# A change to a kernel

A Trainium2 kernel in raw Bass. Each change is traced through the code before it is run; then its result is given, and at the end why.

## The kernel

This version passes the check below. Parts that the changes do not touch are left out, as marked.

~~~python
from contextlib import ExitStack, contextmanager
import concourse.bass as bass
from concourse import mybir
F32 = mybir.dt.float32
F16 = mybir.dt.float16
BF16 = mybir.dt.bfloat16
U32 = mybir.dt.uint32
ALU = mybir.AluOpType
ACT = mybir.ActivationFunctionType
AX = mybir.AxisListType
P = 128
B, NQ, NCTX, D = 2, 512, 1024, 256
T = B * NQ
TT = T // P
QT = NQ // P
KC = D // P
BANK = 512
EPS = 1e-5
# ... lines 19 to 24 stand in the diff
HALF_GRID = 6291456.0
TIE_DOWN = 1.0 - 2.0 ** -23
class Signal:
    def __init__(self, sem):
        self.sem = sem
        self.base = 0
    def at(self, n):
        return self.base + n
    def close(self, n):
        self.base += n
class Chain:
    def __init__(self, sem):
        self.sem = sem
        self.count = 0
        self.offset = None
    def step(self, eng, ins):
        ins.then_inc(self.sem, 1)
        self.count += 1
        eng.wait_ge(self.sem, self.count if self.offset is None else self.offset + self.count)
    @contextmanager
    def loop(self, i, steps, trips):
        before = self.count
# ... lines 47 to 51 left out
class Machine:
    def __init__(self, nc, ctx):
        self.nc = nc
        self.ctx = ctx
# ... lines 56 to 61 stand in the diff
        self.low_done = signal("low_done")
        self.evacuated = signal("evacuated")
        self.variance = signal("variance")
        self.deviation = signal("deviation")
# ... lines 66 to 84 left out
        self.down_done = signal("down_done")
        self.w12_loaded = signal("w12_loaded")
        self.w3_loaded = signal("w3_loaded")
        self.w12_high = signal("w12_high")
# ... lines 89 to 94 stand in the diff
        ahead = (self.evacuated, self.down_done, self.w12_low, self.w3_low, self.products,
                 self.weighted, self.low_done, self.high_done, self.scores, self.probs, self.finished,
                 self.maxed, self.drawn, self.turned, self.row_copied, self.negated)
        with nc.Block(no_gpsimd_drain=True) as block:
            @block.sync
            def _(sp):
                for s in ahead:
                    sp.sem_inc(s.sem, 1)
        for s in ahead:
            s.close(1)
        self.psum = ctx.enter_context(nc.psum_tensor("psum", [P, 8, BANK], F32))
    def block(self):
        return self.nc.Block(no_gpsimd_drain=True)
# ... lines 108 to 111 left out
def load_split(m, items):
    with m.block() as block:
        @block.sync
        def _(sp):
            for staging, source, _, _ in items:
                sp.dma_start(staging, source).then_inc(m.loaded.sem, 16)
        @block.scalar
        def _(act):
            act.wait_ge(m.loaded.sem, m.loaded.at(16 * len(items)))
            for staging, _, high, _ in items:
                act.activation(high, staging, ACT.Copy).then_inc(m.high_done.sem, 1)
        @block.vector
        def _(dve):
            for n, (staging, _, high, low) in enumerate(items):
                dve.wait_ge(m.high_done.sem, m.high_done.at(n + 1))
                dve.tensor_tensor(low, staging, high, ALU.subtract)
# ... lines 128 to 130 left out
    def __init__(self, w, x, rows, n, finish, ones_row=None, bias_row=None):
        self.w, self.x, self.rows, self.n = w, x, rows, n
        self.finish = finish
        self.ones_row, self.bias_row = ones_row, bias_row
# ... lines 135 to 143 left out
def token_stage(m, tmp, src, dst, product=None, gamma=None, beta=None, after=None, ident=None,
# ... lines 145 to 147 left out
        step = m.vchain.step
# ... lines 149 to 251 left out
        def _(act):
            for t in range(TT):
                act.wait_ge(m.products.sem, m.products.at(t + 1))
                for a, b, rows, view in pieces(t):
                    ins = act.activation(high[0:rows, a:b, t * P:(t + 1) * P], view, ACT.Copy)
                ins.then_inc(m.high_done.sem, 1)
        @block.vector
        def _(dve):
            for t in range(TT):
                dve.wait_ge(m.high_done.sem, m.high_done.at(t + 1))
                for a, b, rows, view in pieces(t):
                    ins = dve.tensor_tensor(low[0:rows, a:b, t * P:(t + 1) * P], view,
                                            high[0:rows, a:b, t * P:(t + 1) * P], ALU.subtract)
                ins.then_inc(m.low_done.sem, 1)
# ... lines 266 to 268 left out
def project_transposed(m, w, x, out, n_out, n_tok, bias=None):
    groups = [(c, h) for c in range(n_out) for h in range(n_tok // BANK)]
    with m.block() as block:
# ... lines 272 to 283 left out
        def _(act):
            for g, (c, h) in enumerate(groups):
                act.wait_ge(m.products.sem, m.products.at(g + 1))
                dst = out[0][:, c, h * BANK:(h + 1) * BANK]
# ... lines 288 to 307 left out
def project_values(m, w, x, values, n_tiles, heads, dh, ones_row=None, bias_row=None):
    per_entry = n_tiles // B
    width = heads * dh
    with m.block() as block:
        @block.gpsimd
        def _(pool):
            m.pchain.step(pool, pool.memset(values[:, :, :, :, dh:dh + 1], 1.0))
# ... lines 315 to 328 left out
        def _(act):
            for t in range(n_tiles):
                act.wait_ge(m.products.sem, m.products.at(t + 1))
                act.activation(values[:, t // per_entry, :, t % per_entry, 0:dh],
                               m.psum[:, t % 8, 0:width].rearrange("p (h d) -> p h d", d=dh),
                               ACT.Copy).then_inc(m.high_done.sem, 1)
        @block.vector
        def _(dve):
            for t in range(n_tiles):
                dve.wait_ge(m.high_done.sem, m.high_done.at(t + 1))
                dve.tensor_tensor(values[:, t // per_entry, :, t % per_entry, dh + 1:2 * dh + 1],
                                  m.psum[:, t % 8, 0:width].rearrange("p (h d) -> p h d", d=dh),
                                  values[:, t // per_entry, :, t % per_entry, 0:dh],
                                  ALU.subtract).then_inc(m.low_done.sem, 1)
# ... lines 343 to 345 left out
def project_narrow_values(m, w, x, values, n_tiles, ones_row, bias_row):
    per_entry = n_tiles // B
    heads = PAIRS // B
    with m.block() as block:
        @block.gpsimd
        def _(pool):
            m.pchain.step(pool, pool.memset(values[:, :, :, HEAD_W:], 1.0))
        @block.tensor
        def _(pe):
            for t in range(n_tiles):
# ... lines 356 to 361 left out
                pe.matmul(out, ones_row, bias_row, start=False, stop=True).then_inc(m.products.sem, 1)
        @block.scalar
        def _(act):
            for t in range(n_tiles):
                act.wait_ge(m.products.sem, m.products.at(t + 1))
                first = (t // per_entry) * heads
                act.activation(values[:, first:first + heads, t % per_entry, 0:HEAD_W],
                               m.psum[:, t % 8, 0:D].rearrange("p (h d) -> p h d", d=HEAD_W),
                               ACT.Copy).then_inc(m.evacuated.sem, 1)
# ... lines 371 to 375 left out
        def _(pe):
            for t in range(TT):
                product.multiply(pe, m.psum[:, t, 0:product.n], t).then_inc(m.products.sem, 1)
        @block.vector
        def _(dve):
            for t in range(TT):
                dve.wait_ge(m.products.sem, m.products.at(t + 1))
                product.finish(dve, t, m.psum[:, t, 0:product.n])
    m.products.close(TT)
def store_heads(m, parts, order, scratch, n_tok):
    rows = parts[0].shape[1] * P
    with m.block() as block:
        @block.sync
        def _(sp):
            for place, s in enumerate(order):
                for b in range(B):
                    sp.dma_start(
                        scratch[b * rows:(b + 1) * rows, place, :].rearrange("(c p) q -> p c q", p=P),
# ... lines 394 to 400 stand in the diff
    halves = n_keys // BANK
    units = rounds * tiles
    scale = float(HEAD_W) ** -0.5
    bufs = 4
    body = bufs * tiles
# ... lines 406 to 408 left out
    loads = 3 + 2 * masked
# ... lines 410 to 415 left out
    with ExitStack() as mem:
        def sb(name, shape, dt):
            return mem.enter_context(nc.sbuf_tensor(f"{name}_{nc.next_id()}", shape, dt))
# ... lines 419 to 445 left out
        def pe_step(pe, base, base_round, k):
# ... lines 447 to 482 left out
            if k % tiles == 1 and has(base, k - tiles):
                r = k // tiles - 1
                pe.wait_ge(m.drawn.sem, m.drawn.at(base_round + (r + 1)))
                rows = base_round + (r + lag + 1)
                if not isinstance(rows, int) or rows <= rounds:
                    pe.wait_ge(m.row_copied.sem, m.row_copied.at(rows))
# ... lines 489 to 526 left out
        def dve_step(dve, base, base_round, k):
# ... lines 528 to 546 left out
            if k % tiles == 1 and has(base, k - tiles):
                r = k // tiles - 1
                dve.wait_ge(m.turned.sem, m.turned.at(base_round + (r + 1)))
                view = turned.rearrange("p (t h w) -> p t h w", t=QT, h=2)
                m.vchain.step(dve, dve.reciprocal(recip[:, :, :], view[:, :, :, HEAD_W]))
                first = (base_round + r) * 2
                dst = result[:, :, first:first + 2, :] if isinstance(first, int) else \
                    result[:, :, bass.ds(first, 2), :]
                dve.tensor_tensor(dst, view[:, :, :, 0:HEAD_W],
                                  recip[:, :, :].unsqueeze(3).to_broadcast([P, QT, 2, HEAD_W]),
                                  ALU.mult).then_inc(m.finished.sem, 1)
        def rest(eng, step):
            for k in range(start + loops * body, units + 2):
                whole = k // body
                step(eng, whole * body, whole * bufs, k - whole * body)
        with m.block() as block:
            @block.gpsimd
            def _(pool):
                m.pchain.step(pool, pool.memset(ones[:, :], 1.0))
# ... lines 566 to 571 stand in the diff
                sp.dma_start(q_buf[0:2 * stack, buf, :],
                             q_scr[bass.ds(first, 2 * HEAD_W), :, :].rearrange("f s q -> (f s) q"))\
                  .then_inc(sem, 16)
                for h in range(2):
                    sp.dma_start(k_buf[h * stack:(h + 1) * stack, buf, h, :],
                                 k_scr[bass.ds(first + h * HEAD_W, HEAD_W), :, :]
                                 .rearrange("f s q -> (f s) q")).then_inc(sem, 16)
                    if masked:
                        sp.dma_start(k_buf[mask_at:mask_at + 1, buf, h, :],
                                     mask_rows[bass.ds(r, 1), :]).then_inc(sem, 16)
            def load_values(sp, r, parity):
                per = 2 * tiles * V_COLS
                sp.dma_start(v_buf[:, parity, :, :, :].rearrange("p h t w -> p (h t w)"),
                             values[:, :, :, :].rearrange("p i t w -> p (i t w)")[:, bass.ds(r * per, per)])\
                  .then_inc(m.values_loaded[parity].sem, 16)
            def load_shift(sp, r, parity, buf):
                sp.wait_ge(m.row_copied.sem, m.row_copied.at(r + 1))
                for h in range(2):
                    row = shift_at + h
                    sp.dma_start(q_buf[row:row + 1, buf, :].rearrange("o (t q) -> o t q", t=QT),
                                 shift_row[h * QT:(h + 1) * QT, parity, :])\
                      .then_inc(m.shift_loaded[parity].sem, 16)
            @block.sync
            def _(sp):
                sp.wait_ge(m.ready.sem, m.ready.at(1))
# ... lines 597 to 607 stand in the diff
                        load_shift(sp, g * bufs + (r + 1), (r + 1) % 2, (r + 1) % bufs)
                        sp.wait_ge(m.scores.sem, m.scores.at(g * body + (r + 1) * tiles))
                        load_stack(sp, g * bufs + (r + bufs), r)
                        sp.wait_ge(m.weighted.sem, m.weighted.at(g * body + (r + 1) * tiles))
                        load_values(sp, g * bufs + (r + 2), r % 2)
                for r in range(rounds - bufs, rounds - 1):
                    load_shift(sp, r + 1, (r + 1) % 2, (r + 1) % bufs)
# ... lines 615 to 623 stand in the diff
                    for k in range(start, start + body):
                        pe_step(pe, g * body, g * bufs, k)
                rest(pe, pe_step)
            @block.scalar
            def _(act):
                for k in range(-lead, start):
                    act_step(act, 0, 0, k)
                with act.Fori(0, loops) as g:
                    for k in range(start, start + body):
                        act_step(act, g * body, g * bufs, k)
# ... lines 634 to 639 stand in the diff
                    for k in range(start, start + body):
# ... lines 641 to 647 stand in the diff
        signal.close(32 * (rounds // 2))
    for signal in m.values_loaded:
        signal.close(16 * (rounds // 2))
    for signal in (m.scores, m.probs, m.weighted):
        signal.close(units)
    for signal in (m.candidates, m.maxed):
        signal.close(2 * units)
    for signal in (m.negated, m.row_made, m.row_copied, m.drawn, m.turned, m.finished):
        signal.close(rounds)
def wide_attention(m, ident, q_scr, k_scr, values, result, n_keys, heads, dh):
# ... lines 658 to 664 left out
    rows = 2 * dh
    loads = 5
    with ExitStack() as mem:
        def sb(name, shape, dt):
            return mem.enter_context(nc.sbuf_tensor(f"{name}_{nc.next_id()}", shape, dt))
# ... lines 670 to 684 left out
        def pe_step(pe, base, k, pair):
            first = isinstance(base, int) and base + k
# ... lines 687 to 759 left out
        def dve_step(dve, base, k, pair):
            if not (isinstance(base, int) and base + k < 0):
                u = k
                for h in range(halves):
                    dve.wait_ge(m.high_done.sem, m.high_done.at(base * halves + (u * halves + h + 1)))
                    dve.tensor_tensor(pt_lo[:, u % 2, h * 4:(h + 1) * 4, :],
                                      turn_bank(u, h).rearrange("p (j q) -> p j q", q=P),
                                      pt_hi[:, u % 2, h * 4:(h + 1) * 4, :],
                                      ALU.subtract).then_inc(m.low_done.sem, 1)
            if not (isinstance(base, int) and base + k + 3 >= units):
# ... lines 770 to 774 left out
                dve.tensor_scalar(shift[:, u % 4:u % 4 + 1], neg_max[:, u % 4:u % 4 + 1], scale,
                                  LN_P_SCALE, ALU.mult, ALU.add).then_inc(m.maxima.sem, 1)
            if k % QT == 1 and not (isinstance(base, int) and base + k < QT):
                normalise(dve, base, k // QT - 1, pair)
        def normalise(dve, base, head, pair):
# ... lines 780 to 785 left out
            dst = result[:, :, i, :] if isinstance(i, int) else \
                result[:, :, bass.ds(i, 1), :].rearrange("p t o d -> p t (o d)")
            dve.tensor_tensor(dst, out[:, :, 0:dh], rb, ALU.mult).then_inc(m.finished.sem, 1)
        rounds = units // 8
        with m.block() as block:
            def load(sp, i, par):
                sem = m.operands[par].sem
                head = bass.ds(i * dh, dh)
                for s, at in ((0, 0), (1, 1)):
                    sp.dma_start(q_buf[at * dh:(at + 1) * dh, par, :], q_scr[head, s, :]).then_inc(sem, 16)
                for at in range(2):
                    sp.dma_start(k_buf[at * dh:(at + 1) * dh, par, :], k_scr[head, 0, :]).then_inc(sem, 16)
                sp.dma_start(kl_buf[0:dh, par, :], k_scr[head, 1, :]).then_inc(sem, 16)
# ... lines 799 to 840 left out
    for par in range(2):
        m.operands[par].close(16 * loads * (pairs // 2))
    m.scores.close(units)
    m.maxima.close(units)
    m.probs.close(units)
    m.probs_t.close(units * halves)
    m.high_done.close(units * halves)
# ... lines 848 to 875 stand in the diff
    with nc.sbuf_tensor("gelu_out", [P, 2, BANK], F32) as full, m.block() as block:
        @block.tensor
        def _(pe):
            for g, (c, h) in enumerate(groups):
# ... lines 880 to 896 left out
        def _(dve):
            for g, (c, h) in enumerate(groups):
# ... lines 899 to 901 left out
                dve.tensor_tensor(out[1][:, c, h * BANK:(h + 1) * BANK], full[:, g % 2, :], hi,
                                  ALU.subtract).then_inc(m.low_done.sem, 1)
# ... lines 904 to 906 left out
FFN_H = 704
FFN_BLOCKS = FFN_H // FP4_BLOCK
FFN_ROWS = [P] * (FFN_H // P) + [FFN_H % P]
MOE_H = 682
MOE_ROWS = [P] * (MOE_H // P) + [MOE_H % P]
MOE_CH = len(MOE_ROWS)
EXPERTS, TOP = 8, 4
SLOTS = EXPERTS + 1
def gate_up(m, x, wg, wu, hid):
    half = FFN_H // 2
    with m.nc.sbuf_tensor("silu_out", [P, 2, 2, half], F32) as silu, m.block() as block:
# ... lines 918 to 940 left out
        def _(dve):
            for t in range(TT):
                dve.wait_ge(m.act_ready.sem, m.act_ready.at(t + 1))
                dve.wait_ge(m.products.sem, m.products.at(2 * t + 2))
                dve.tensor_tensor(hid[:, t, :].rearrange("p (s q) -> p s q", s=2),
                                  m.psum[:, (t % 2) * 4 + 2:(t % 2) * 4 + 4, 0:half],
                                  silu[:, t % 2, :, :], ALU.mult).then_inc(m.low_done.sem, 1)
# ... lines 948 to 984 left out
            def _(act):
                act.wait_ge(m.ready.sem, m.ready.at(1))
                act.activation(gate[:, :, :], gate[:, :, :], ACT.Exp).then_inc(m.act_ready.sem, 1)
    m.ready.close(1)
    m.act_ready.close(1)
def mixture(m, x, w12_dram, w3_dram, weights, acc):
    nc = m.nc
    per = MOE_CH * 2
    with ExitStack() as mem:
        def sb(name, shape, dt):
            return mem.enter_context(nc.sbuf_tensor(name, shape, dt))
# ... lines 996 to 1006 left out
        full = MOE_H // P
        tail = MOE_ROWS[-1]
# ... lines 1009 to 1020 left out
        with m.block() as block:
# ... lines 1022 to 1088 left out
            def _(act):
                split_w12_high(act, 0)
                with act.Fori(0, last) as e:
                    act_expert(act, e, True)
                act_expert(act, last, False)
            def dve_expert(dve, e, more):
                for u in range(per):
                    half, c = divmod(u, MOE_CH)
# ... lines 1097 to 1106 left out
                    if u == 2:
# ... lines 1108 to 1110 left out
                        dve.tensor_tensor(w3_lo[:, 0:full, :], w3[:, 0:full, :], w3_hi[:, 0:full, :],
                                          ALU.subtract).then_inc(m.w3_low.sem, 1)
                if more:
                    split_w12_low(dve, e + 1)
                for t in range(TT):
# ... lines 1116 to 1119 left out
                    dve.scalar_tensor_tensor(acc[:, t, :], m.psum[:, 4 + t % 4, 0:D], w, acc[:, t, :],
                                             ALU.mult, ALU.add).then_inc(m.down_done.sem, 1)
            @block.vector
            def _(dve):
                m.vchain.step(dve, dve.memset(acc[:, :, :], 0.0))
                split_w12_low(dve, 0)
                with dve.Fori(0, last) as e, m.vchain.loop(e, 1, last):
                    dve_expert(dve, e, True)
                dve_expert(dve, last, False)
# ... lines 1129 to 1141 left out
def flamingo_gated_kernel(nc, a, out, stop=99):
    ctx = ExitStack()
    with ctx:
        m = Machine(nc, ctx)
        used = {}
        def sb(name, shape, dt, scope=ctx):
            used[name] = used.get(name, 0) + 1
            return scope.enter_context(nc.sbuf_tensor(f"{name}_{used[name]}", shape, dt))
        ident = sb("ident", [P, P], F32)
# ... lines 1151 to 1154 left out
        ones_row = sb("ones_row", [1, P], F32)
        fold = sb("fold", [P, 64], F32)
        tmp = {"stats": sb("stats", [P, TT, 6], F32), "mv": sb("mv", [P, TT, 2], F32),
               "rstd": sb("rstd", [P, TT], F32)}
        dram = lambda name, shape, dt: nc.dram_tensor(name, shape, dt, kind="Internal").ap()
        q0_scr = dram("q0_scr", (B * D, 3, NQ), F16)
        k0_scr = dram("k0_scr", (B * D, 3, NCTX), F16)
        k1_scr = dram("k1_scr", (B * D, 3, NQ), F16)
# ... lines 1163 to 1166 left out
        def gated(i):
            def finish(dve, t, view):
                return dve.scalar_tensor_tensor(res[:, t, :], view, tanh_g[:, i:i + 1], res[:, t, :],
                                                ALU.mult, ALU.add)
            return finish
        def add_residual(dve, t, view):
            return dve.tensor_tensor(z[:, t, :], view, z[:, t, :], ALU.add)
        def load_all(items, extra=None):
            with m.block() as block:
                @block.sync
                def _(sp):
                    for dst, src in items:
                        sp.dma_start(dst, src).then_inc(m.loaded.sem, 16)
                    sp.wait_ge(m.loaded.sem, m.loaded.at(16 * len(items)))
            m.loaded.close(16 * len(items))
        def row(name):
            return a[name].rearrange("(o n) -> o n", o=1)
        def everywhere(name):
            return row(name).to_broadcast([P, a[name].shape[0]])
        def weight(name):
            return a[name].rearrange("(c p) n -> p c n", p=P)
        def column(name):
            return a[name + "_columns"]
# ... lines 1190 to 1193 left out
            def _(act):
                act.activation(tanh_g[:, :], tanh_g[:, :], ACT.Tanh)
            @block.gpsimd
            def _(pool):
                m.pchain.step(pool, pool.memset(ones_row[:, :], 1.0))
                m.pchain.step(pool, pool.tensor_tensor(fold[:, :], ident[:, 0:64], ident[:, 64:P], ALU.add))
        x_views = tuple(v[:, :, :] for v in x_t)
        def norm_and_turn(**more):
            token_stage(m, tmp, res, z, ident=ident[:, :], x_t=x_views, **more)
        def pair_of(name, shape, scope):
            return tuple(sb(f"{name}_{s}", shape, F16, scope)[tuple([slice(None)] * len(shape))]
                         for s in ("hi", "lo"))
        def split_weights(names, kc, scope):
            outs = [pair_of(name, [P, kc, a[name].shape[1]], scope) for name in names]
            with ExitStack() as staging:
                items = []
                for name, (high, low) in zip(names, outs):
                    st = sb(f"{name}_f32", [P, kc, a[name].shape[1]], F32, staging)
                    items.append((st[:, :, :], weight(name), high, low))
# ... lines 1213 to 1222 stand in the diff
                qb = sb("qb", [P, KC], F32, scope)
                kb = sb("kb", [P, KC], F32, scope)
                vb = sb("vb", [1, D], F32, scope)
                mask = sb("mask", [P, B, NCTX], F32, scope)
                top = sb("mask_top", [P, B], F32, scope)
                mask_row = sb("mask_row", [1, B, NCTX], F16, scope)
# ... lines 1229 to 1237 left out
                with m.block() as block:
                    @block.vector
                    def _(dve):
# ... lines 1241 to 1254 left out
                        shape = [P, B, rounds, NCTX // P]
# ... lines 1256 to 1261 left out
                    def _(sp):
# ... lines 1263 to 1269 left out
                        sp.wait_ge(m.stored.sem, m.stored.at(16 * B))
                m.ready.close(1)
                m.stored.close(16 * B)
                q_t = pair_of("q_t", [P, KC, T], scope)
                k_t = pair_of("k_t", [P, KC, B * NCTX], scope)
                project_transposed(m, wq, x_views, q_t, KC, T, qb)
                project_transposed(m, wk, c_t, k_t, KC, B * NCTX, kb)
                project_narrow_values(m, wv, c_t, values, B * NCTX // P, ones_row[:, :], vb[:, :])
# ... lines 1278 to 1339 stand in the diff
                hid = sb("ffn_hid", [P, TT, FFN_H], F32, scope)
# ... lines 1341 to 1373 stand in the diff
                    @block.vector
# ... lines 1375 to 1402 stand in the diff
                    a_t = pair_of("a2_t", [P, 4, T], scope)
                    transpose_split(m, ident[:, :],
# ... lines 1405 to 1411 stand in the diff
        if stop > 6:
            with ExitStack() as scope:
                gate = sb("gate", [P, TT, EXPERTS], F32, scope)
                weights = sb("expert_weights", [P, SLOTS, TT], F32, scope)
                with ExitStack() as s:
# ... lines 1417 to 1428 left out
                    def _(dve):
                        for t in range(TT):
                            dve.scalar_tensor_tensor(res[:, t, :], acc[:, t, :], tanh_g[:, 3:4],
                                                     res[:, t, :], ALU.mult, ALU.add)
        with m.block() as block:
            @block.sync
            def _(sp):
                shown = res if stop in (4, 5, 6, 7, 99) else z
                sp.dma_start(out.rearrange("b (t p) d -> p (b t) d", p=P), shown[:, :, :])\
                  .then_inc(m.stored.sem, 16)
                sp.wait_ge(m.stored.sem, m.stored.at(16))
def turn_weight(m, ident, src, row_chunks, col_chunks, dst, col_sizes=None):
    sizes = col_sizes or [P] * col_chunks
    groups = [(c, r) for c in range(col_chunks) for r in range(0, len(row_chunks), 4)]
    with m.block() as block:
        def extent(c, r):
            rows = row_chunks[r:r + 4]
# ... lines 1446 to 1456 left out
        def _(act):
            for g, (c, r) in enumerate(groups):
                n, at, size = extent(c, r)
                act.wait_ge(m.products.sem, m.products.at(g + 1))
                act.activation(dst[0][0:n, c, at:at + size], m.psum[0:n, g % 8, 0:size],
                               ACT.Copy).then_inc(m.high_done.sem, 1)
        @block.vector
        def _(dve):
            for g, (c, r) in enumerate(groups):
                n, at, size = extent(c, r)
                dve.wait_ge(m.high_done.sem, m.high_done.at(g + 1))
                dve.tensor_tensor(dst[1][0:n, c, at:at + size], m.psum[0:n, g % 8, 0:size],
                                  dst[0][0:n, c, at:at + size], ALU.subtract).then_inc(m.low_done.sem, 1)
# ... lines 1470 to 1473 left out
def kernel(**inputs):
# ... lines 1475 to 1497 left out
    for name, v in laid.items():
        v = np.ascontiguousarray(v)
        feeds["in_" + name] = v
        aps[name] = nc.dram_tensor("in_" + name, v.shape, _mybir.dt.from_np(v.dtype),
                                   kind="ExternalInput").ap()
# ... lines 1503 to 1506 left out
~~~

## The check

Each version is built for the chip and then run in the instruction-level simulator with its race detector on. The run must end, and the outputs must be finite and agree with the reference within bounds. A version can fail by a data race, a semaphore race, a deadlock, NaN or inf, wrong values, a read of memory that it has not written, or a refusal by the build. The simulator fills memory that was never written with NaN and refuses most reads of bytes that still belong to an earlier tile.

## Change 1, to the kernel above

~~~diff
--- before.py
+++ after.py
@@ -19,6 +19,7 @@
 HEAD_W = 16
 PAIRS = B * D // HEAD_W
 V_COLS = 32
+ASIDE = 1024
 MASK_FLOOR = -60000.0
 LN_P_SCALE = 10 * 0.6931471805599453
 FP4_BLOCK = 16
@@ -56,6 +57,7 @@
         def signal(name):
             return Signal(ctx.enter_context(nc.semaphore(name)))
         self.loaded = signal("loaded")
+        self.constants = signal("constants")
         self.stored = signal("stored")
         self.products = signal("products")
         self.high_done = signal("high_done")
@@ -89,6 +91,9 @@
         self.w12_low = signal("w12_low")
         self.w3_high = signal("w3_high")
         self.w3_low = signal("w3_low")
+        self.staged = (signal("staged_even"), signal("staged_odd"))
+        self.scales = signal("scales")
+        self.raw_loaded = signal("raw_loaded")
         self.vchain = Chain(ctx.enter_context(nc.semaphore("vchain")))
         self.achain = Chain(ctx.enter_context(nc.semaphore("achain")))
         self.pchain = Chain(ctx.enter_context(nc.semaphore("pchain")))
@@ -394,7 +399,8 @@
                         parts[s][:, :, b * n_tok:(b + 1) * n_tok]).then_inc(m.stored.sem, 16)
             sp.wait_ge(m.stored.sem, m.stored.at(16 * B * len(order)))
     m.stored.close(16 * B * len(order))
-def narrow_attention(m, ident, fold, q_scr, k_scr, values, result, n_keys, mask_rows=None, mask_bias=None):
+def narrow_attention(m, ident, fold, q_scr, k_scr, values, result, n_keys, mask_rows=None, mask_bias=None,
+                     preload=(), aside=None, first_on_vector=None):
     nc = m.nc
     rounds = PAIRS // 2
     tiles = n_keys // P
@@ -566,6 +572,8 @@
                 m.pchain.step(pool, pool.memset(q_buf[mask_at:mask_at + 1, :, :], 1.0))
                 m.pchain.step(pool, pool.memset(k_buf[:, :, :, :], 0.0))
                 pool.sem_inc(m.ready.sem, 1)
+                if aside is not None:
+                    aside(pool)
             def load_stack(sp, r, buf):
                 sem = m.stack_loaded[buf].sem
                 first = r * 2 * HEAD_W
@@ -597,11 +605,13 @@
                 for h in range(2):
                     for buf in range(bufs):
                         sp.dma_start(k_buf[shift_at + h:shift_at + h + 1, buf, h, :], ones[:, :])\
-                          .then_inc(m.loaded.sem, 16)
+                          .then_inc(m.constants.sem, 16)
                 for r in range(bufs):
                     load_stack(sp, r, r)
                 for r in range(2):
                     load_values(sp, r, r)
+                for dst, source in preload:
+                    sp.dma_start(dst, source).then_inc(m.loaded.sem, 16)
                 load_shift(sp, 0, 0, 0)
                 with sp.Fori(0, rounds // bufs - 1) as g:
                     for r in range(bufs):
@@ -615,9 +625,10 @@
                     if r + 2 < rounds:
                         sp.wait_ge(m.weighted.sem, m.weighted.at((r + 1) * tiles))
                         load_values(sp, r + 2, r % 2)
+                sp.wait_ge(m.loaded.sem, m.loaded.at(len(preload) * 16))
             @block.tensor
             def _(pe):
-                pe.wait_ge(m.loaded.sem, m.loaded.at(2 * bufs * 16))
+                pe.wait_ge(m.constants.sem, m.constants.at(2 * bufs * 16))
                 for k in range(-lead, start):
                     pe_step(pe, 0, 0, k)
                 with pe.Fori(0, loops) as g:
@@ -634,6 +645,8 @@
                 rest(act, act_step)
             @block.vector
             def _(dve):
+                if first_on_vector is not None:
+                    first_on_vector(dve)
                 for k in range(-lead, start):
                     dve_step(dve, 0, 0, k)
                 with dve.Fori(0, loops) as g, m.vchain.loop(g, bufs, loops):
@@ -641,7 +654,8 @@
                         dve_step(dve, g * body, g * bufs, k)
                 rest(dve, dve_step)
     m.ready.close(1)
-    m.loaded.close(2 * bufs * 16)
+    m.loaded.close(len(preload) * 16)
+    m.constants.close(2 * bufs * 16)
     for signal in m.stack_loaded:
         signal.close(16 * loads * (rounds // bufs))
     for signal in m.shift_loaded:
@@ -848,28 +862,71 @@
     m.low_done.close(units * halves)
     m.weighted.close(units)
     m.finished.close(pairs + 1)
-def quantise(m, tmp, src, dst, n_blocks):
+def split_aside(m, pool, staging, pieces):
+    def load(n):
+        source, high, _ = pieces[n]
+        slot = staging[:, n % 2, 0:high.shape[1] * high.shape[2]]
+        pool.dma_start(slot.rearrange("p (c n) -> p c n", n=high.shape[2]), source)\
+            .then_inc(m.staged[n % 2].sem, 16)
+    for n in range(2):
+        load(n)
+    for n, (_, high, low) in enumerate(pieces):
+        full = staging[:, n % 2, 0:high.shape[1] * high.shape[2]]\
+            .rearrange("p (c n) -> p c n", n=high.shape[2])
+        pool.wait_ge(m.staged[n % 2].sem, m.staged[n % 2].at(16 * (n // 2 + 1)))
+        m.pchain.step(pool, pool.tensor_copy(high, full))
+        m.pchain.step(pool, pool.tensor_tensor(low, full, high, ALU.subtract))
+        if n + 2 < len(pieces):
+            load(n + 2)
+    for parity in range(2):
+        m.staged[parity].close(16 * len(pieces[parity::2]))
+def quantise(chain, tmp, src, dst, n_blocks):
     rows = src.shape[0]
     size = n_blocks * FP4_BLOCK
     amax, inv = tmp["amax"][0:rows, 0:n_blocks], tmp["inv"][0:rows, 0:n_blocks]
     xn, grid = (tmp["quant"][0:rows, j, 0:size] for j in range(2))
     def blocks(a):
         return a.rearrange("p (n b) -> p n b", b=FP4_BLOCK)
-    def program(dve):
-        step = m.vchain.step
+    def program(eng):
+        step = chain.step
         each = [rows, n_blocks, FP4_BLOCK]
-        step(dve, dve.tensor_reduce(amax, src, AX.X, ALU.max, apply_absolute_value=True))
-        step(dve, dve.tensor_scalar(amax, amax, 1.0 / 6.0, 1e-12, ALU.mult, ALU.max))
-        step(dve, dve.reciprocal(inv, amax))
-        step(dve, dve.tensor_scalar(inv, inv, TIE_DOWN, None, ALU.mult))
-        step(dve, dve.tensor_tensor(blocks(xn), src, inv.unsqueeze(2).to_broadcast(each), ALU.mult))
-        step(dve, dve.tensor_scalar(grid.bitcast(U32), xn.bitcast(U32), 0x7F800000, None,
+        step(eng, eng.tensor_reduce(amax, src, AX.X, ALU.max, apply_absolute_value=True))
+        step(eng, eng.tensor_scalar(amax, amax, 1.0 / 6.0, 1e-12, ALU.mult, ALU.max))
+        step(eng, eng.reciprocal(inv, amax))
+        step(eng, eng.tensor_scalar(inv, inv, TIE_DOWN, None, ALU.mult))
+        step(eng, eng.tensor_tensor(blocks(xn), src, inv.unsqueeze(2).to_broadcast(each), ALU.mult))
+        step(eng, eng.tensor_scalar(grid.bitcast(U32), xn.bitcast(U32), 0x7F800000, None,
                                     ALU.bitwise_and))
-        step(dve, dve.tensor_scalar(grid, grid, 1.0, HALF_GRID, ALU.max, ALU.mult))
-        step(dve, dve.tensor_tensor(xn, xn, grid, ALU.add))
-        step(dve, dve.tensor_tensor(xn, xn, grid, ALU.subtract))
-        return dve.tensor_tensor(dst, blocks(xn), amax.unsqueeze(2).to_broadcast(each), ALU.mult)
+        step(eng, eng.tensor_scalar(grid, grid, 1.0, HALF_GRID, ALU.max, ALU.mult))
+        step(eng, eng.tensor_tensor(xn, xn, grid, ALU.add))
+        step(eng, eng.tensor_tensor(xn, xn, grid, ALU.subtract))
+        return eng.tensor_tensor(dst, blocks(xn), amax.unsqueeze(2).to_broadcast(each), ALU.mult)
     return program
+def scales_of(m, dve, views, amax, inv):
+    m.vchain.step(dve, dve.memset(amax, 1.0))
+    for first, view in views:
+        m.vchain.step(dve, dve.tensor_reduce(amax[0:view.shape[0], first:first + view.shape[1]], view,
+                                             AX.X, ALU.max, apply_absolute_value=True))
+    m.vchain.step(dve, dve.tensor_scalar(amax, amax, 1.0 / 6.0, 1e-12, ALU.mult, ALU.max))
+    m.vchain.step(dve, dve.reciprocal(inv, amax))
+    dve.tensor_scalar(inv, inv, TIE_DOWN, None, ALU.mult).then_inc(m.scales.sem, 1)
+def quantise_by_comparing(m, pool, tmp, src, amax, inv):
+    rows, n_blocks = src.shape[0], src.shape[1]
+    size = n_blocks * FP4_BLOCK
+    xn, grid, high = (tmp[0:rows, j, 0:size].rearrange("p (n b) -> p n b", b=FP4_BLOCK)
+                      for j in range(3))
+    each = [rows, n_blocks, FP4_BLOCK]
+    def step(ins):
+        m.pchain.step(pool, ins)
+    step(pool.tensor_tensor(xn, src, inv.unsqueeze(2).to_broadcast(each), ALU.mult))
+    step(pool.tensor_tensor(grid, xn, xn, ALU.mult))
+    step(pool.tensor_scalar(high, grid, 16.0, 2.0 * HALF_GRID, ALU.is_ge, ALU.mult))
+    step(pool.tensor_scalar(grid, grid, 4.0, HALF_GRID, ALU.is_ge, ALU.mult))
+    step(pool.tensor_tensor(grid, grid, high, ALU.add))
+    step(pool.tensor_scalar(grid, grid, HALF_GRID, None, ALU.add))
+    step(pool.tensor_tensor(xn, xn, grid, ALU.add))
+    step(pool.tensor_tensor(xn, xn, grid, ALU.subtract))
+    step(pool.tensor_tensor(src, xn, amax.unsqueeze(2).to_broadcast(each), ALU.mult))
 def feed_forward_gelu(m, w, x, out, bias, n_out):
     groups = [(c, h) for c in range(n_out) for h in range(T // BANK)]
     nc = m.nc
@@ -1213,10 +1270,41 @@
                 load_split(m, items)
             return outs
         norm_and_turn()
+        later = {name: pair_of(name, [P, a[name].shape[0] // P, a[name].shape[1]], ctx)
+                 for name in ("L1_xattn_Wq", "L1_xattn_Wk", "L1_xattn_Wv", "L1_xattn_Wo")}
+        s_raw, s_l0 = ExitStack(), ExitStack()
+        wg = sb("wg", [P, 6, D], F32, s_raw)
+        wu = sb("wu", [P, 6, D], F32, s_raw)
+        wd = sb("wd", [P, KC, FFN_H], F32, s_raw)
+        first_used = ["L0_xattn_" + w for w in ("co_w", "sq_w", "sk_w", "sv_w", "so_w", "fi_w", "fo_w")]
+        for name in first_used:
+            later[name] = pair_of(name, [P, a[name].shape[0] // P, a[name].shape[1]], s_l0)
+        def pieces_of(name):
+            chunks, n = a[name].shape[0] // P, a[name].shape[1]
+            per = max(1, min(chunks, ASIDE // n))
+            high, low = later[name]
+            return [(weight(name)[:, c:c + per, :], high[:, c:c + per, :], low[:, c:c + per, :])
+                    for c in range(0, chunks, per)]
+        def params(scope, *wanted):
+            buffers, loads = {}, []
+            for kind, name in wanted:
+                full = "L0_xattn_" + name if kind != "row1" else "L1_xattn_" + name
+                if kind == "column":
+                    buf, source = sb(full, [P, a[full + "_columns"].shape[1]], F32, scope), column(full)
+                elif kind == "spread":
+                    buf, source = sb(full, [P, D], F32, scope), everywhere(full)
+                else:
+                    buf, source = sb(full, [1, D], F32, scope), row(full)
+                buffers[name] = buf
+                loads.append((buf[:, :], source))
+            return buffers, loads
         with ExitStack() as s_ctx:
             result = sb("heads_out", [P, QT, B * 16, 16], F32, s_ctx)
-            values = sb("values0", [P, PAIRS, NCTX // P, V_COLS], F32, s_ctx)
-            mask_bias = sb("mask_bias", [P, B, PAIRS // 2 // B, NCTX // P], F32, s_ctx)
+            co, co_loads = params(s_ctx, ("row", "co_b"), ("spread", "co_g"), ("spread", "co_be"),
+                                  ("column", "sq_b"), ("column", "sk_b"), ("row", "sv_b"))
+            s_values = ExitStack()
+            values = sb("values0", [P, PAIRS, NCTX // P, V_COLS], F32, s_values)
+            mask_bias = sb("mask_bias", [P, B, PAIRS // 2 // B, NCTX // P], F32, s_values)
             with ExitStack() as scope:
                 wq, wk, wv = split_weights(["L0_xattn_cq_w", "L0_xattn_ck_w", "L0_xattn_cv_w"], KC, scope)
                 c_t = split_weights(["ctx_t"], KC, scope)[0]
@@ -1278,62 +1366,90 @@
                 store_heads(m, q_t, (0, 1, 0), q0_scr, NQ)
                 store_heads(m, k_t, (0, 0, 1), k0_scr, NCTX)
             if stop > 1:
+                s_aside = ExitStack()
+                staging = sb("aside_staging", [P, 2, ASIDE], F32, s_aside)
+                aside_tmp = sb("aside_tmp", [P, 3, FFN_H], F32, s_aside)
+                raw_amax = sb("raw_amax", [P, 280], F32, s_aside)
+                raw_inv = sb("raw_inv", [P, 280], F32, s_aside)
+                full = FFN_H // P
+                tail = FFN_H % P
+                raw_loads, views = [], []
+                for dst, name in ((wg, "L0_ffn_w_gate"), (wu, "L0_ffn_w_up")):
+                    raw_loads.append((dst[:, 0:full, :],
+                                      a[name][0:full * P, :].rearrange("(c p) n -> p c n", p=P)))
+                    raw_loads.append((dst[0:tail, full, :], a[name][full * P:FFN_H, :]))
+                    views += [dst[:, c:c + 2, :].rearrange("p c (n b) -> p (c n) b", b=FP4_BLOCK)
+                              for c in range(0, full - 1, 2)]
+                    views += [v.rearrange("p (n b) -> p n b", b=FP4_BLOCK)
+                              for v in (dst[:, full - 1, :], dst[0:tail, full, :])]
+                raw_loads.append((wd[:, :, :], weight("L0_ffn_w_down")))
+                views += [wd[:, c, :].rearrange("p (n b) -> p n b", b=FP4_BLOCK) for c in range(KC)]
+                firsts = [sum(v.shape[1] for v in views[:i]) for i in range(len(views))]
+                views = list(zip(firsts, views))
+                def raw_scales(dve):
+                    dve.wait_ge(m.raw_loaded.sem, m.raw_loaded.at(16 * len(raw_loads)))
+                    scales_of(m, dve, views, raw_amax[:, :], raw_inv[:, :])
+                def split_and_quantise(pool):
+                    for dst, source in raw_loads:
+                        pool.dma_start(dst, source).then_inc(m.raw_loaded.sem, 16)
+                    split_aside(m, pool, staging, [piece for name in first_used for piece in pieces_of(name)])
+                    pool.wait_ge(m.scales.sem, m.scales.at(1))
+                    for first, v in views:
+                        rows, blocks = v.shape[0], slice(first, first + v.shape[1])
+                        quantise_by_comparing(m, pool, aside_tmp, v, raw_amax[0:rows, blocks],
+                                              raw_inv[0:rows, blocks])
                 narrow_attention(m, ident[:, :], fold[:, :], q0_scr, k0_scr, values, result, NCTX, mask_scr,
-                                 mask_bias[:, :, :, :].rearrange("p b r t -> p (b r t)"))
-            def self_output(prefix):
-                with ExitStack() as scope:
-                    w, = split_weights([prefix + "_w"], KC, scope)
-                    b = sb(prefix + "_b", [1, D], F32, scope)
-                    g = sb(prefix + "_g", [P, D], F32, scope)
-                    be = sb(prefix + "_be", [P, D], F32, scope)
-                    load_all([(b[:, :], row(prefix + "_b")), (g[:, :], everywhere(prefix + "_g")),
-                              (be[:, :], everywhere(prefix + "_be"))])
-                    token_stage(m, tmp, z, z, Product(w, x_views, [P] * KC, D, add_residual,
-                                                      ones_row[:, :], b[:, :]),
-                                g[:, :], be[:, :], None, ident[:, :], x_views)
+                                 mask_bias[:, :, :, :].rearrange("p b r t -> p (b r t)"), co_loads,
+                                 split_and_quantise, raw_scales)
+                s_aside.close()
+                m.raw_loaded.close(16 * len(raw_loads))
+                m.scales.close(1)
+            s_values.close()
+            def self_output(prefix, p):
+                token_stage(m, tmp, z, z, Product(later["L0_xattn_" + prefix + "_w"], x_views, [P] * KC, D,
+                                                  add_residual, ones_row[:, :], p[prefix + "_b"][:, :]),
+                            p[prefix + "_g"][:, :], p[prefix + "_be"][:, :], None, ident[:, :], x_views)
             def head_source(t, c):
                 first = (t // QT) * 16 + 8 * c
                 return result[:, t % QT, first:first + 8, :].rearrange("p h d -> p (h d)")
             if stop > 1:
                 transpose_split(m, ident[:, :], head_source, [P] * KC, *x_views)
-                self_output("L0_xattn_co")
+                self_output("co", co)
             if stop > 2:
+                so, so_loads = params(s_ctx, ("row", "so_b"), ("spread", "so_g"), ("spread", "so_be"))
                 values1 = sb("values1", [P, PAIRS, NQ // P, V_COLS], F32, s_ctx)
                 with ExitStack() as scope:
-                    wq, wk, wv = split_weights(["L0_xattn_sq_w", "L0_xattn_sk_w", "L0_xattn_sv_w"], KC, scope)
-                    qb = sb("sqb", [P, KC], F32, scope)
-                    kb = sb("skb", [P, KC], F32, scope)
-                    vb = sb("svb", [1, D], F32, scope)
-                    load_all([(qb[:, :], column("L0_xattn_sq_b")), (kb[:, :], column("L0_xattn_sk_b")),
-                              (vb[:, :], row("L0_xattn_sv_b"))])
+                    wq, wk, wv = (later["L0_xattn_" + w] for w in ("sq_w", "sk_w", "sv_w"))
                     q_t = pair_of("sq_t", [P, KC, T], scope)
                     k_t = pair_of("sk_t", [P, KC, T], scope)
-                    project_transposed(m, wq, x_views, q_t, KC, T, qb)
-                    project_transposed(m, wk, x_views, k_t, KC, T, kb)
-                    project_narrow_values(m, wv, x_views, values1, TT, ones_row[:, :], vb[:, :])
+                    project_transposed(m, wq, x_views, q_t, KC, T, co["sq_b"])
+                    project_transposed(m, wk, x_views, k_t, KC, T, co["sk_b"])
+                    project_narrow_values(m, wv, x_views, values1, TT, ones_row[:, :],
+                                          co["sv_b"][:, :])
                     store_heads(m, q_t, (0, 1, 0), q0_scr, NQ)
                     store_heads(m, k_t, (0, 0, 1), k1_scr, NQ)
-                narrow_attention(m, ident[:, :], fold[:, :], q0_scr, k1_scr, values1, result, NQ)
+                with ExitStack() as s_aside:
+                    staging = sb("aside_staging", [P, 2, ASIDE], F32, s_aside)
+                    wanted = [piece for name in later if name not in first_used for piece in pieces_of(name)]
+                    narrow_attention(m, ident[:, :], fold[:, :], q0_scr, k1_scr, values1, result, NQ,
+                                     preload=so_loads,
+                                     aside=lambda pool: split_aside(m, pool, staging, wanted))
                 transpose_split(m, ident[:, :], head_source, [P] * KC, *x_views)
-                self_output("L0_xattn_so")
+                self_output("so", so)
         if stop > 3:
             with ExitStack() as scope:
-                fi, = split_weights(["L0_xattn_fi_w"], KC, scope)
-                fo, = split_weights(["L0_xattn_fo_w"], 8, scope)
-                fib = sb("fib", [P, 8], F32, scope)
-                b = sb("fob", [1, D], F32, scope)
-                g = sb("fog", [P, D], F32, scope)
-                be = sb("fobe", [P, D], F32, scope)
-                load_all([(fib[:, :], column("L0_xattn_fi_b")), (b[:, :], row("L0_xattn_fo_b")),
-                          (g[:, :], everywhere("L0_xattn_fo_g")), (be[:, :], everywhere("L0_xattn_fo_be"))])
+                fi, fo = later["L0_xattn_fi_w"], later["L0_xattn_fo_w"]
+                f, f_loads = params(scope, ("column", "fi_b"), ("row", "fo_b"), ("spread", "fo_g"),
+                                    ("spread", "fo_be"))
+                load_all(f_loads)
                 hid = pair_of("gelu", [P, 8, T], scope)
-                feed_forward_gelu(m, fi, x_views, hid, fib, 8)
+                feed_forward_gelu(m, fi, x_views, hid, f["fi_b"], 8)
                 token_stage(m, tmp, z, z, Product(fo, hid, [P] * 8, D, add_residual, ones_row[:, :],
-                                                  b[:, :]),
-                            g[:, :], be[:, :], lambda dve, t: gated(0)(dve, t, z[:, t, :]))
+                                                  f["fo_b"][:, :]),
+                            f["fo_g"][:, :], f["fo_be"][:, :], lambda dve, t: gated(0)(dve, t, z[:, t, :]))
+        s_l0.close()
         if stop > 4:
             with ExitStack() as scope:
-                quant_ctx = ExitStack()
                 wg_t = pair_of("wg_t", [P, KC, FFN_H], scope)
                 wu_t = pair_of("wu_t", [P, KC, FFN_H], scope)
                 wd_t = pair_of("wd_t", [P, 6, D], scope)
@@ -1341,33 +1457,12 @@
                 tmp["amax"] = sb("amax", [P, 6 * D // 16], F32, scope)
                 tmp["inv"] = sb("inv", [P, 6 * D // 16], F32, scope)
                 tmp["quant"] = sb("quant", [P, 2, 6 * D], F32, scope)
-                with ExitStack() as ws:
-                    wg = sb("wg", [P, 6, D], F32, ws)
-                    wu = sb("wu", [P, 6, D], F32, ws)
-                    wd = sb("wd", [P, KC, FFN_H], F32, ws)
-                    items = []
-                    for dst, name in ((wg, "L0_ffn_w_gate"), (wu, "L0_ffn_w_up")):
-                        items.append((dst[:, 0:5, :], a[name][0:640, :].rearrange("(c p) n -> p c n", p=P)))
-                        items.append((dst[0:64, 5, :], a[name][640:704, :]))
-                    items.append((wd[:, :, :], weight("L0_ffn_w_down")))
-                    load_all(items)
-                    views = []
-                    for wt in (wg, wu):
-                        views.append((wt[:, 0:5, :].rearrange("p c (n b) -> p (c n) b", b=16), 80))
-                        views.append((wt[0:64, 5, :].rearrange("p (n b) -> p n b", b=16), 16))
-                    for c in range(KC):
-                        views.append((wd[:, c, :].rearrange("p (n b) -> p n b", b=16), FFN_BLOCKS))
-                    with m.block() as block:
-                        @block.vector
-                        def _(dve):
-                            for v, n in views:
-                                m.vchain.step(dve, quantise(m, tmp, v, v, n)(dve))
-                    for wt, dst in ((wg, wg_t), (wu, wu_t)):
-                        turn_weight(m, ident, wt, FFN_ROWS, KC, dst)
-                    turn_weight(m, ident, wd, [P] * KC, 6, wd_t, FFN_ROWS)
+                for wt, dst in ((wg, wg_t), (wu, wu_t)):
+                    turn_weight(m, ident, wt, FFN_ROWS, KC, dst)
+                turn_weight(m, ident, wd, [P] * KC, 6, wd_t, FFN_ROWS)
                 def quantise_tile(dve, t):
                     v = z[:, t, :].rearrange("p (n b) -> p n b", b=FP4_BLOCK)
-                    return quantise(m, tmp, v, v, D // FP4_BLOCK)(dve)
+                    return quantise(m.vchain, tmp, v, v, D // FP4_BLOCK)(dve)
                 norm_and_turn(after=quantise_tile)
                 gate_up(m, x_views, wg_t, wu_t, hid)
                 with m.block() as block:
@@ -1375,28 +1470,29 @@
                     def _(dve):
                         for t in range(0, TT, 2):
                             v = hid[:, t:t + 2, :].rearrange("p t (n b) -> p (t n) b", b=16)
-                            m.vchain.step(dve, quantise(m, tmp, v, v, 2 * FFN_BLOCKS)(dve))
+                            m.vchain.step(dve, quantise(m.vchain, tmp, v, v, 2 * FFN_BLOCKS)(dve))
                 h_t = pair_of("hid_t", [P, 6, T], scope)
                 transpose_split(m, ident[:, :],
                                 lambda t, c: hid[:, t, c * P:c * P + FFN_ROWS[c]], FFN_ROWS, *h_t)
                 norm_and_turn(product=Product(wd_t, h_t, FFN_ROWS, D, gated(2)))
+        s_raw.close()
         if stop > 5:
             with ExitStack() as s_ctx:
                 values = sb("values2", [P, B, 8, NCTX // P, 129], F16, s_ctx)
                 result = sb("heads_out2", [P, QT, B * 8, 64], F32, s_ctx)
                 with ExitStack() as scope:
                     c_t = split_weights(["ctx_t"], KC, scope)[0]
-                    wq, = split_weights(["L1_xattn_Wq"], KC, scope)
+                    wq = later["L1_xattn_Wq"]
                     with ExitStack() as s:
                         q_t = pair_of("q2_t", [P, 4, T], s)
                         project_transposed(m, wq, x_views, q_t, 4, T)
                         store_heads(m, q_t, (0, 1), q2_scr, NQ)
-                    wk, = split_weights(["L1_xattn_Wk"], KC, scope)
+                    wk = later["L1_xattn_Wk"]
                     with ExitStack() as s:
                         k_t = pair_of("k2_t", [P, 4, B * NCTX], s)
                         project_transposed(m, wk, c_t, k_t, 4, B * NCTX)
                         store_heads(m, k_t, (0, 1), k2_scr, NCTX)
-                    wv, = split_weights(["L1_xattn_Wv"], KC, scope)
+                    wv = later["L1_xattn_Wv"]
                     project_values(m, wv, c_t, values, B * NCTX // P, 8, 64)
                 wide_attention(m, ident[:, :], q2_scr, k2_scr, values, result, NCTX, 8, 64)
                 with ExitStack() as scope:
@@ -1405,7 +1501,7 @@
                                     lambda t, c: result[:, t % QT, (t // QT) * 8 + 2 * c:
                                                         (t // QT) * 8 + 2 * c + 2, :]
                                     .rearrange("p h d -> p (h d)"), [P] * 4, *a_t)
-                    wo, = split_weights(["L1_xattn_Wo"], 4, scope)
+                    wo = later["L1_xattn_Wo"]
                     b = sb("bo", [1, D], F32, scope)
                     load_all([(b[:, :], row("L1_xattn_bo"))])
                     norm_and_turn(product=Product(wo, a_t, [P] * 4, D, gated(1), ones_row[:, :], b[:, :]))
~~~

### Trace

1. The hunks in order.
- Constants: `ASIDE = 1024`. New semaphores `constants`, `staged` (two), `scales`, `raw_loaded`.
- `narrow_attention`: new arguments `preload`, `aside`, `first_on_vector`. The constant rows of `k_buf` now count on `constants`; the preload DMAs count on `loaded`.
- `split_aside`: Pool loads two staging slots and splits weights into high and low parts.
- `quantise` takes a chain. `scales_of` (Vector) and `quantise_by_comparing` (Pool) are new.
- Main body: `later` weight pairs; `wg`, `wu`, `wd` under `s_raw`; L0 pairs under `s_l0`; parameters under `s_ctx`; `values0` and `mask_bias` under `s_values`.
- FFN: the load and Vector quantise block is removed. Later `split_weights` calls become `later[...]`.

2. `constants` against `loaded`. Bufs = 4, so SP issues 8 DMAs of `ones`, and `pe.wait_ge(m.constants.sem, m.constants.at(2 * bufs * 16))` waits for 128, the full total. `m.constants.close(2 * bufs * 16)` makes the second call wait for 256. Could a preload increment satisfy this wait? No: it goes to `loaded`. That one gets 6 x 16 = 96 in the first call and 3 x 16 = 48 in the second, awaited by SP at the end and closed by the same amounts. The Trainium skill's DMA page warns that only the full count proves landing; both waits use full counts.

3. Staging in `split_aside`, first call. co, sq, sk, sv, so have n = 256 and two chunks, so one piece each of 512 elements. fi has n = 1024, per = 1, two pieces of 1024. fo has eight chunks, per = 4, two pieces of 1024. That is nine pieces, each at most `ASIDE`.
- n = 0 waits `staged[0]` for 16, copies, subtracts, then loads piece 2 into slot 0. Does that DMA overwrite a slot still being read? `m.pchain.step` after the subtract waits for its completion before `load(n + 2)`.
- n = 4 waits for 48 on slot 0. n = 7 waits for 64 on slot 1. n = 8 waits for 80 on slot 0, and no load follows.
- One DMA per parity semaphore is in flight, so counts do not mix. Closing adds 16 x 5 and 16 x 4, matching 80 and 64.
- Second call: Wq, Wk, Wv (taking 512 columns) and Wo make one piece each of 1024; slot waits start at 96 and 80. Consistent.

4. Raw weights. Pool issues five DMAs; Vector waits `m.raw_loaded.at(16 * len(raw_loads))` = 80, all of them. Views for `wg`: c = 0 and 2 give 32 blocks each, chunk 4 gives 16, the tail 16, together 96. `wu` gives 96, `wd` 44 + 44. The sum is 280, equal to the width of `raw_amax`. The tail covers rows 0:64; `memset(amax, 1.0)` fills the other rows of those columns before the whole-array `tensor_scalar` and `reciprocal`, so these read no unwritten bytes. Rows 64:128 of chunk 5 of `wg` are neither loaded nor reduced, and `turn_weight` gets `FFN_ROWS` with a final 64.

5. Can Pool read `raw_inv` early, or `wg` before it lands? The final `tensor_scalar(inv, ...)` carries `.then_inc(m.scales.sem, 1)` and Pool waits `m.scales.at(1)`. That increment follows vchain waits on every earlier operation, and Vector's wait on `raw_loaded` precedes those, so landing is transitive. Pool's in-place write of `src` comes after Vector's reductions for the same reason. The unfenced final Vector write touches only `raw_inv`, which `dve_step` does not use.

6. Deadlock? Vector now starts with a wait on DMAs issued by Pool. Pool issues them right after `pool.sem_inc(m.ready.sem, 1)`, waiting on nothing from Vector first. Pool's later wait on `scales` needs only Vector's prologue, which waits on none of PE or ScalarE. No cycle. In `vchain`, the prologue steps raise `count` outside the loop, before `vchain.loop` records `before`.

7. Arithmetic of the comparing quantiser. HALF_GRID = 1.5 x 2^22, where fp32 spacing is 0.5. For |x| < 2 the grid is HALF_GRID, step 0.5. For 2 <= |x| < 4 it is 2 HALF_GRID, step 1. From 4 up it is 1 + 1 + 2 = 4 HALF_GRID, step 2. The old form used the exponent times HALF_GRID, giving the same three values. Could squaring round 2 - 2^-23 up to 4? Its square is about 4 - 2^-21, and spacing below 4 is 2^-22, so it stays below. The grid sums are exact. Scratch: `aside_tmp` holds 704 per slot; the largest view is 44 x 16 = 704. Each of the nine operations goes through `pchain`, so Pool waits for each one before the next.

8. Operands. All Pool operands are SBUF: staging, pairs, `wg`, scratch. None is in PSUM. The fp32 to fp16 copy and the mixed subtraction are ordinary elementwise forms. The skill does not say that comparison in a Pool `tensor_scalar` is refused, so this is a remaining uncertainty rather than a finding. The new DMAs cast nothing.

9. Removed waits and first reads. The old `load_all` of `sq_b`, `sk_b`, `sv_b`, `co_*` is replaced by the preload in attention 1, which SP awaits before the block ends. `so_*` likewise in attention 2. `f_loads` still uses `load_all`. The `later` L0 pairs are written in attention 1, first read by `self_output("co", co)` afterwards. L1 pairs are written in attention 2, read after `stop > 5`. `no_gpsimd_drain=True` raises the question whether Pool's last write is complete at block exit: the last `pchain` step makes Pool wait for it.

10. Scopes. `s_raw` opens before `s_l0`; `s_l0` closes first. `s_aside` closes before `s_values`, and `so` and `values1` are allocated after that. Allocation stays nested, and neither `aside_staging` nor `values0` is used after closing.

11. Space, partly formed. Residents are roughly 26 KiB, L1 pairs 16, raw 17.5, L0 pairs 26, result and parameters 12, `values0` 32.5: about 130. The projection scope adds about 59: near 189 KiB. Attention 1 adds about 18.5 plus its own buffers, partly left out. Usable space is about 208 KiB per partition by the SBUF page, so no overflow is shown, though the total cannot be closed.

12. Weighing: no race, cycle or unwritten read appears. The riskiest new access is Pool's in-place quantisation of `wg`, `wu`, `wd` beside Vector's reductions, closed by `pool.wait_ge(m.scales.sem, m.scales.at(1))`. What remains is SBUF space and Pool's comparison form. The forecast is that the version should pass.

Verdict before the run: it passes the check (chance of passing: 79 in 100).

### Result

The version passed the check.

## Why change 1 passed

A near version was refused by the build:

~~~text
AssertionError: tensor_scalar on nc.gpsimd: op0=bitwise_and and op1=bypass must each be one of bypass, add, subtract, mult, max, min, is_equal, is_gt, is_ge, is_le, is_lt, the Pool engine's TENSOR_SCALAR op set (neuron-cc: NCC_IXCG966 "Instruction engine check failed (Pool)"; a bit-vector op pair is a Vector-engine-only form there, NCC_IBIR766). not_equal and the bit-vector ops run on nc.vector.tensor_scalar; divide, pow, mod and abs_max on neither engine's tensor_scalar
  line 568, in narrow_attention: @block.gpsimd
  line 575, in _: aside(pool)
  line 1371, in split_and_quantise: m.pchain.step(pool, quantise(m.pchain, aside_tmp, v, v, 32, False)(pool))
[cut]
~~~

From that version to this one (the hunks that bear on the fault; 3 others are left out):

~~~diff
--- before.py
+++ after.py
@@ -645,4 +646,6 @@
             @block.vector
             def _(dve):
+                if first_on_vector is not None:
+                    first_on_vector(dve)
                 for k in range(-lead, start):
                     dve_step(dve, 0, 0, k)
@@ -888,14 +891,5 @@
         step = chain.step
         each = [rows, n_blocks, FP4_BLOCK]
-        if reduces:
-            step(eng, eng.tensor_reduce(amax, src, AX.X, ALU.max, apply_absolute_value=True))
-        else:
-            mag = blocks(grid)
-            step(eng, eng.tensor_scalar(mag.bitcast(U32), src.bitcast(U32), 0x7FFFFFFF, None,
-                                        ALU.bitwise_and))
-            for half in (8, 4, 2):
-                step(eng, eng.tensor_tensor(mag[:, :, 0:half], mag[:, :, 0:half],
-                                            mag[:, :, half:2 * half], ALU.max))
-            step(eng, eng.tensor_tensor(amax.unsqueeze(2), mag[:, :, 0:1], mag[:, :, 1:2], ALU.max))
+        step(eng, eng.tensor_reduce(amax, src, AX.X, ALU.max, apply_absolute_value=True))
         step(eng, eng.tensor_scalar(amax, amax, 1.0 / 6.0, 1e-12, ALU.mult, ALU.max))
         step(eng, eng.reciprocal(inv, amax))
@@ -909,4 +903,29 @@
         return eng.tensor_tensor(dst, blocks(xn), amax.unsqueeze(2).to_broadcast(each), ALU.mult)
     return program
+def scales_of(m, dve, views, amax, inv):
+    m.vchain.step(dve, dve.memset(amax, 1.0))
+    for first, view in views:
+        m.vchain.step(dve, dve.tensor_reduce(amax[0:view.shape[0], first:first + view.shape[1]], view,
+                                             AX.X, ALU.max, apply_absolute_value=True))
+    m.vchain.step(dve, dve.tensor_scalar(amax, amax, 1.0 / 6.0, 1e-12, ALU.mult, ALU.max))
+    m.vchain.step(dve, dve.reciprocal(inv, amax))
+    dve.tensor_scalar(inv, inv, TIE_DOWN, None, ALU.mult).then_inc(m.scales.sem, 1)
+def quantise_by_comparing(m, pool, tmp, src, amax, inv):
+    rows, n_blocks = src.shape[0], src.shape[1]
+    size = n_blocks * FP4_BLOCK
+    xn, grid, high = (tmp[0:rows, j, 0:size].rearrange("p (n b) -> p n b", b=FP4_BLOCK)
+                      for j in range(3))
+    each = [rows, n_blocks, FP4_BLOCK]
+    def step(ins):
+        m.pchain.step(pool, ins)
+    step(pool.tensor_tensor(xn, src, inv.unsqueeze(2).to_broadcast(each), ALU.mult))
+    step(pool.tensor_tensor(grid, xn, xn, ALU.mult))
+    step(pool.tensor_scalar(high, grid, 16.0, 2.0 * HALF_GRID, ALU.is_ge, ALU.mult))
+    step(pool.tensor_scalar(grid, grid, 4.0, HALF_GRID, ALU.is_ge, ALU.mult))
+    step(pool.tensor_tensor(grid, grid, high, ALU.add))
+    step(pool.tensor_scalar(grid, grid, HALF_GRID, None, ALU.add))
+    step(pool.tensor_tensor(xn, xn, grid, ALU.add))
+    step(pool.tensor_tensor(xn, xn, grid, ALU.subtract))
+    step(pool.tensor_tensor(src, xn, amax.unsqueeze(2).to_broadcast(each), ALU.mult))
 def feed_forward_gelu(m, w, x, out, bias, n_out):
     groups = [(c, h) for c in range(n_out) for h in range(T // BANK)]
@@ -1350,36 +1369,40 @@
                 s_aside = ExitStack()
                 staging = sb("aside_staging", [P, 2, ASIDE], F32, s_aside)
-                aside_tmp = {"amax": sb("aside_amax", [P, FFN_BLOCKS], F32, s_aside),
-                             "inv": sb("aside_inv", [P, FFN_BLOCKS], F32, s_aside),
-                             "quant": sb("aside_quant", [P, 2, FFN_H], F32, s_aside)}
+                aside_tmp = sb("aside_tmp", [P, 3, FFN_H], F32, s_aside)
+                raw_amax = sb("raw_amax", [P, 280], F32, s_aside)
+                raw_inv = sb("raw_inv", [P, 280], F32, s_aside)
+                full = FFN_H // P
+                tail = FFN_H % P
+                raw_loads, views = [], []
+                for dst, name in ((wg, "L0_ffn_w_gate"), (wu, "L0_ffn_w_up")):
+                    raw_loads.append((dst[:, 0:full, :],
+                                      a[name][0:full * P, :].rearrange("(c p) n -> p c n", p=P)))
+                    raw_loads.append((dst[0:tail, full, :], a[name][full * P:FFN_H, :]))
+                    views += [dst[:, c:c + 2, :].rearrange("p c (n b) -> p (c n) b", b=FP4_BLOCK)
+                              for c in range(0, full - 1, 2)]
+                    views += [v.rearrange("p (n b) -> p n b", b=FP4_BLOCK)
+                              for v in (dst[:, full - 1, :], dst[0:tail, full, :])]
+                raw_loads.append((wd[:, :, :], weight("L0_ffn_w_down")))
+                views += [wd[:, c, :].rearrange("p (n b) -> p n b", b=FP4_BLOCK) for c in range(KC)]
+                firsts = [sum(v.shape[1] for v in views[:i]) for i in range(len(views))]
+                views = list(zip(firsts, views))
+                def raw_scales(dve):
+                    dve.wait_ge(m.raw_loaded.sem, m.raw_loaded.at(16 * len(raw_loads)))
+                    scales_of(m, dve, views, raw_amax[:, :], raw_inv[:, :])
                 def split_and_quantise(pool):
-                    n = 0
-                    for dst, name in ((wg, "L0_ffn_w_gate"), (wu, "L0_ffn_w_up")):
-                        full = FFN_H // P * P
-                        pool.dma_start(dst[:, 0:full // P, :],
-                                       a[name][0:full, :].rearrange("(c p) n -> p c n", p=P))\
-                            .then_inc(m.raw_loaded.sem, 16)
-                        pool.dma_start(dst[0:FFN_H - full, full // P, :], a[name][full:FFN_H, :])\
-                            .then_inc(m.raw_loaded.sem, 16)
-                    pool.dma_start(wd[:, :, :], weight("L0_ffn_w_down")).then_inc(m.raw_loaded.sem, 16)
+                    for dst, source in raw_loads:
+                        pool.dma_start(dst, source).then_inc(m.raw_loaded.sem, 16)
                     split_aside(m, pool, staging, [piece for name in first_used for piece in pieces_of(name)])
-                    pool.wait_ge(m.raw_loaded.sem, m.raw_loaded.at(5 * 16))
-                    for wt in (wg, wu):
-                        for c in range(0, 6, 2):
-                            if c < 4:
-                                v = wt[:, c:c + 2, :].rearrange("p c (n b) -> p (c n) b", b=FP4_BLOCK)
-                                m.pchain.step(pool, quantise(m.pchain, aside_tmp, v, v, 32, False)(pool))
-                            else:
-                                for v in (wt[:, 4, :], wt[0:FFN_H % P, 5, :]):
-                                    v = v.rearrange("p (n b) -> p n b", b=FP4_BLOCK)
-                                    m.pchain.step(pool, quantise(m.pchain, aside_tmp, v, v, 16, False)(pool))
-                    for c in range(KC):
-                        v = wd[:, c, :].rearrange("p (n b) -> p n b", b=FP4_BLOCK)
-                        m.pchain.step(pool, quantise(m.pchain, aside_tmp, v, v, FFN_BLOCKS, False)(pool))
+                    pool.wait_ge(m.scales.sem, m.scales.at(1))
+                    for first, v in views:
+                        rows, blocks = v.shape[0], slice(first, first + v.shape[1])
+                        quantise_by_comparing(m, pool, aside_tmp, v, raw_amax[0:rows, blocks],
+                                              raw_inv[0:rows, blocks])
                 narrow_attention(m, ident[:, :], fold[:, :], q0_scr, k0_scr, values, result, NCTX, mask_scr,
                                  mask_bias[:, :, :, :].rearrange("p b r t -> p (b r t)"), co_loads,
-                                 split_and_quantise)
+                                 split_and_quantise, raw_scales)
                 s_aside.close()
-                m.raw_loaded.close(5 * 16)
+                m.raw_loaded.close(16 * len(raw_loads))
+                m.scales.close(1)
             s_values.close()
             def self_output(prefix, p):
~~~

The easiest place to break is the Pool quantiser of `wg`, `wu` and `wd`. The deciding rule comes from the message: a Pool `tensor_scalar` takes only bypass, add, subtract, mult, max, min, is_equal, is_gt, is_ge, is_le, is_lt.

In the near version, `quantise(..., False)` on Pool first issues the mask `0x7FFFFFFF` with `ALU.bitwise_and`. By code order that is the refused instruction, though the message names no constant. The exponent mask `0x7F800000`, issued a few steps later, would meet the same rule (not run).

The passing version removes both masks from Pool. The absolute maximum goes to Vector in `scales_of`, through `tensor_reduce(..., apply_absolute_value=True)`. The exponent mask becomes `pool.tensor_scalar(high, grid, 16.0, 2.0 * HALF_GRID, ALU.is_ge, ALU.mult)` and its companion with 4.0. Their operations and the remaining `ALU.add` are all in the listed set. `quantise` keeps its own `bitwise_and`, but the printed calls now give it Vector.

The split creates a handoff between engines. Vector waits for 5 x 16 = 80 on `raw_loaded`; its last write increments `scales`, and `pool.wait_ge(m.scales.sem, m.scales.at(1))` holds Pool until the scales exist. `first_on_vector(dve)` runs before attention work, so no wait on PE or ScalarE can block it.

The trace in hindsight. The forecast was right. Step 8 came nearest to the decisive point but left it open: whether Pool accepts a comparison in `tensor_scalar`. The message lists is_ge, and the pass settles it for the build. Steps 4 to 6 soundly close the handoff: 96 + 96 + 88 = 280 blocks, 80 on `raw_loaded`, one increment on `scales`. Step 7's three grids, 1, 2 and 4 times `HALF_GRID`, also recount correctly.



Step 11 rested partly on left-out allocations; the build settles that the kernel fits. Step 3's widths of the weights rest on unprinted input shapes, inferred from `q2_t` and `gelu`. Nothing here was run on a chip.

To carry over. When elementwise code written for Vector is moved to Pool, check each `tensor_scalar` operation against Pool's own set; a bit mask must be re-expressed or stay on Vector, and the new cross-engine result needs a wait.
